# AdaLN-modulated Mamba blocks followed by a routed mixture of experts

A Trainium2 kernel in Tile, and a series of changes to it. Each change is traced through the code, then its result is given.

The kernel normalises and modulates each sequence, runs NL Mamba layers over it in chunks of Q = 128 tokens, and then sends the tokens through routed and shared experts. One loop over t software-pipelines the Mamba part: in each step every stage works on its own item, for example mix(t), gram(t + 1), transposes(t + 2) and project_out(t - 2). TensorE makes projections, transposes and chunk products in PSUM, Vector, Scalar and gpsimd do the elementwise work, and DMA broadcasts the decay rows through a DRAM tile. Pools with a fixed number of slots per tag hold the intermediates, and the framework derives every wait and every slot release from the order in which the code writes the stages.

## The inputs

The reference program's inputs, by name, type and shape:

~~~text
L0_attn_x: float32 [8, 512, 128]
L0_attn_W_in: float32 [4, 128, 776]
L0_attn_conv_w: float32 [4, 512, 4]
L0_attn_conv_b: float32 [4, 512]
L0_attn_dt_bias: float32 [4, 8]
L0_attn_A_log: float32 [4, 8]
L0_attn_D: float32 [4, 8]
L0_attn_gate_norm_w: float32 [4, 256]
L0_attn_W_out: float32 [4, 256, 128]
L0_attn_block_norm_w: float32 [4, 128]
L0_attn_final_norm_w: float32 [128]
L0_ffn_norm_weight: float32 [128]
L0_ffn_router_w: float32 [8, 128]
L0_ffn_sw1: float32 [128, 512]
L0_ffn_sb1: float32 [512]
L0_ffn_sw2: float32 [512, 128]
L0_ffn_sb2: float32 [128]
L0_ffn_ew1: float32 [8, 128, 512]
L0_ffn_eb1: float32 [8, 512]
L0_ffn_ew2: float32 [8, 512, 128]
L0_ffn_eb2: float32 [8, 128]
L0_c: float32 [8, 128]
L0_wmod: float32 [128, 768]
~~~

## The kernel

This version passes the check below. Parts that the changes do not touch are left out, as marked.

~~~python
from contextlib import ExitStack
import concourse.bass as bass
import concourse.tile as tile
from concourse import mybir
from concourse._compat import with_exitstack
from concourse.masks import make_identity
F32 = mybir.dt.float32
I32 = mybir.dt.int32
AF = mybir.ActivationFunctionType
ALU = mybir.AluOpType
AX = mybir.AxisListType
PSUM = bass.MemoryType.PSUM
P = 128
Q = 128
HD = 32
GROUP = 2
TT = 256
LEAD = 4
@with_exitstack
def adaln_mamba_moe(
    ctx: ExitStack,
    tc: tile.TileContext,
# ... lines 23 to 46 left out
):
    nc = tc.nc
    B, L, DM = x.shape
    NL, _, NPROJ = W_in.shape
    DI = W_out.shape[1]
    NH = D.shape[1]
    E, _, FH = ew1.shape
    NC = L // Q
    NB = DI // P
    NX = NB + 2
    KT = conv_w.shape[2]
    HB = P // HD
    FK = FH // P
    DT0 = NPROJ - NH
    E1 = E + 1
    T = B * L
    ER = T
    NT = (2 * T + E * (TT - 1)) // TT
    RW = DM + 2
    const = ctx.enter_context(tc.tile_pool(name="const", bufs=1))
    stay = ctx.enter_context(tc.tile_pool(name="stay", bufs=B // 2))
    small = ctx.enter_context(tc.tile_pool(name="small", bufs=4))
    norm = ctx.enter_context(tc.tile_pool(name="norm", bufs=4))
    cT = const.tile([P, B], F32, name="cT")
    wm = const.tile([P, 6 * DM], F32, name="wm")
    bw = const.tile([P, NL + 1], F32, name="bw")
    nw = bw[:, NL:]
    gw = const.tile([P, NL, NB], F32, name="gw")
    cw = const.tile([P, NL, NX, KT], F32, name="cw")
    cbias = const.tile([P, NL, NX], F32, name="cbias")
    dtb = const.tile([P, NL, NH], F32, name="dtb")
    negA = const.tile([P, NL, NH], F32, name="negA")
    Dch = const.tile([P, NL, NB], F32, name="Dch")
    fw = const.tile([P, DM], F32, name="fw")
# ... lines 81 to 87 left out
    ident = const.tile([P, P], F32, name="ident")
    make_identity(nc, ident)
    ones = const.tile([P, P], F32, name="ones")
    nc.gpsimd.memset(ones, 1.0)
    upto = const.tile([P, P], F32, name="upto")
# ... lines 93 to 95 left out
    unread = const.tile([P, DM], F32, name="unread")
    mhalf = const.tile([P, 2 * NC], F32, name="mhalf")
    nc.gpsimd.memset(mhalf, -0.5)
    sc = const.tile([P, B], F32, name="sc")
    nc.scalar.activation(sc, cT, AF.Silu)
    scb = const.tile([P, B, P], F32, name="scb")
# ... lines 102 to 122 left out
    def step(gen):
        return gen is not None and next(gen, gen) is not gen
    def finish(gen):
        while step(gen):
            pass
    def rsqrt(dst, src, scale, eps):
        nc.gpsimd.tensor_scalar(dst, src, scale, eps, ALU.mult, ALU.add)
        nc.gpsimd.tensor_tensor(dst, dst, mhalf[:, : dst.shape[1]], ALU.pow)
    def squares(ht, ss):
        for s in range(NC):
            nc.scalar.activation(unread, ht[:, s, :], AF.Square, accum_out=ss[:, s : s + 1])
    def layernorm_mod(xt, scale, shift, ht, name, on_pool):
        st = small.tile([P, NC, 6], F32, tag="st", name=f"st{name}")
        mv = small.tile([P, NC, 2], F32, tag="mv", name=f"mv{name}")
        rs = small.tile([P, NC], F32, tag="rs", name=f"rs{name}")
        off = small.tile([P, G2], F32, tag="poff", name=f"off{name}")[:, :NC]
        for s in range(NC):
            nc.vector.bn_stats(st[:, s, :], xt[:, s, :])
        for s in range(NC):
            nc.vector.bn_aggr(mv[:, s, :], st[:, s, :])
        yield
        rsqrt(rs, mv[:, :, 1], 1.0, 1e-5)
        if on_pool:
            eng = nc.gpsimd
            for s in range(NC):
                eng.tensor_scalar(
                    ht[:, s, :], xt[:, s, :], mv[:, s, 0:1], rs[:, s : s + 1], ALU.subtract, ALU.mult
                )
        else:
            eng = nc.vector
            nc.gpsimd.tensor_mul(off, mv[:, :, 0], rs)
            nc.gpsimd.tensor_scalar_mul(off, off, -1.0)
            yield
            for s in range(NC):
                nc.scalar.activation(
                    ht[:, s, :], xt[:, s, :], AF.Identity, bias=off[:, s : s + 1], scale=rs[:, s : s + 1]
                )
        yield
        eng.tensor_mul(ht, ht, scale.unsqueeze(1).to_broadcast([P, NC, DM]))
        eng.tensor_add(ht, ht, shift.unsqueeze(1).to_broadcast([P, NC, DM]))
        yield
    def rms_transposed(b, eps, wcol, name, bank, pool, rest=1, on_pool=False):
        ht = hs[b]
        ss = small.tile([P, NC], F32, tag="ss", name=f"ss{name}")
        squares(ht, ss)
        yield
        rs = small.tile([P, NC], F32, tag="rs", name=f"rr{name}")
        rsqrt(rs, ss, 1.0 / DM, eps)
        yield
        hn = norm.tile([P, NC, DM], F32, tag="hn", name=f"hn{name}")
        for s in range(NC):
            if on_pool:
                nc.gpsimd.tensor_scalar_mul(hn[:, s, :], ht[:, s, :], rs[:, s : s + 1])
            else:
                nc.scalar.activation(hn[:, s, :], ht[:, s, :], AF.Copy, scale=rs[:, s : s + 1])
        for _ in range(rest):
            yield
        pt = bank(f"pt{name}")
        for s in range(NC):
            nc.tensor.transpose(pt[:, s * P : (s + 1) * P], hn[:, s, :], ident)
        hT = pool.tile([P, L], F32, tag="hT", name=f"hT{name}")
        nc.scalar.activation(hT, pt[:, :L], AF.Copy, scale=wcol)
        hTs[b] = hT
    hTs, hp, xp, xs = {}, {}, {}, {}
    G2 = 2 * NC
    fp = ctx.enter_context(tc.tile_pool(name="fp", bufs=1))
    fx = ctx.enter_context(tc.tile_pool(name="fx", bufs=B // 2))
    frow = ctx.enter_context(tc.tile_pool(name="frow", bufs=2))
    f2 = ctx.enter_context(tc.tile_pool(name="f2", bufs=2))
    lists = ctx.enter_context(tc.tile_pool(name="lists", bufs=1, space=bass.MemoryType.DRAM))
    rwT = fp.tile([P, E], F32, name="rwT")
    b1 = fp.tile([P, E1, FK], F32, name="b1")
    b2 = fp.tile([P, DM], F32, name="b2")
    rank = fp.tile([P, E], F32, name="rank")
    below = fp.tile([P, P], F32, name="below")
    base = fp.tile([P, E], F32, name="base")
    tok = fp.tile([P, G2], F32, name="tok")
    blank = fp.tile([P, 2, RW], F32, name="blank")
    taken = [fp.tile([P, E], F32, name="taken0")]
    xg = lists.tile([E * ER + TT, RW], F32, name="xg")
    yg = lists.tile([2 * T + NT * TT, DM], F32, name="yg")
    mods = lists.tile([B, 4, DM], F32, name="mods")
    exact = dict(allow_small_or_imprecise_dtypes=True)
    nc.gpsimd.memset(taken[0], 0.0)
    nc.gpsimd.memset(blank, 0.0)
    nc.gpsimd.iota(blank[:, :, DM + 1], pattern=[[1, 2]], base=2 * T, channel_multiplier=2, **exact)
    def clear_lists():
        n = 2 * TT
        for k, r in enumerate(range(0, E * ER + TT, n)):
            n = min(n, E * ER + TT - r)
            nc.sync.dma_start(
                xg[r : r + n, :].rearrange("(n p s) w -> p n (s w)", p=P, s=2),
                blank.rearrange("p s w -> p (s w)").unsqueeze(1).to_broadcast([P, n // TT, 2 * RW]),
            )
            if k % 3 == 2 or k >= 36:
                yield
    def prepare_experts(pool):
# ... lines 220 to 222 left out
        mod, mag = (pool.tile([P, NH, Q], F32, tag="dV", name=n)[:, :4, :DM] for n in ("mod", "mag"))
# ... lines 224 to 252 left out
    def power(v, name, on_pool):
        n = v.shape[1]
        y = small.tile([P, G2], F32, tag="py", name=f"py{name}")[:, :n]
# ... lines 256 to 258 left out
        t = small.tile([P, G2], F32, tag="pt", name=f"pt{name}")[:, :n]
# ... lines 260 to 266 left out
    def mean_squares(h, eps, name, on_pool):
        n = h.shape[1]
        ss = small.tile([P, G2], F32, tag="pss", name=f"pss{name}")[:, :n]
        for j in range(n):
            nc.scalar.activation(unread, h[:, j, :], AF.Square, accum_out=ss[:, j : j + 1])
            if j % NC == NC - 1:
                yield
        v = small.tile([P, G2], F32, tag="pv", name=f"pv{name}")[:, :n]
        nc.vector.tensor_scalar(v, ss, 1.0 / DM, eps, ALU.mult, ALU.add)
        return power(v, name, on_pool)
    def rejoin(g):
# ... lines 278 to 281 left out
        for b in seqs:
            md.append(norm.tile([P, NC, DM], F32, tag="hn", name=f"md{b}"))
# ... lines 284 to 286 left out
        def both(k):
            for i, t in enumerate(parts):
                yield t, md[i][:, k, :].unsqueeze(1).to_broadcast([P, NC, DM])
# ... lines 290 to 303 left out
        mv = small.tile([P, G2, 2], F32, tag="pmv", name=f"mvF{g}")[:, :n]
        for i in range(len(seqs)):
            st = small.tile([P, NC, 6], F32, tag="st", name=f"stF{g}_{i}")
# ... lines 307 to 311 left out
        v = small.tile([P, G2], F32, tag="pv", name=f"pvL{g}")[:, :n]
# ... lines 313 to 316 left out
        off = small.tile([P, G2], F32, tag="poff", name=f"off{g}")[:, :n]
# ... lines 318 to 334 left out
        rows = [rowpools[-1].tile([P, G2, RW], F32, tag=f"row{c}", name=f"row{c}_{g}")[:, :n] for c in range(2)]
# ... lines 336 to 362 left out
        def t3(tag):
            return f2.tile([P, G2, E], F32, tag=tag, name=f"{tag}{g}")[:, :n]
        def t2(tag):
            return f2.tile([P, G2], F32, tag=tag, name=f"{tag}{g}")[:, :n]
        def wide(col):
            return col.unsqueeze(2).to_broadcast([P, n, E])
# ... lines 369 to 375 left out
        def first_largest(src, k):
            m, r, oh = t2(f"m{k}"), t2(f"r{k}"), t3(f"oh{k}")
            nc.vector.tensor_reduce(m, src, AX.X, ALU.max)
            nc.vector.tensor_tensor(oh, src, wide(m), ALU.is_equal)
            nc.vector.tensor_mul(oh, oh, rk)
            nc.vector.tensor_reduce(r, oh, AX.X, ALU.max)
            nc.vector.tensor_tensor(oh, oh, wide(r), ALU.is_equal)
            return m, oh
# ... lines 384 to 405 left out
        taken.append(fp.tile([P, E], F32, name=f"taken{g + 1}"))
# ... lines 407 to 417 left out
        for c, oh in enumerate((oh1, oh2)):
            nc.vector.tensor_mul(oh, oh, pos)
            ix = rowpools[-1].tile([P, G2], mybir.dt.uint32, tag=f"ix{c}", name=f"ix{c}_{g}")[:, :n]
# ... lines 421 to 425 left out
        yield
    def scatter(to, of, ix, group):
        i = nc.gpsimd.indirect_dma_start(
            out=to, out_offset=bass.IndirectOffsetOnAxis(ap=ix, axis=0), in_=of, in_offset=None
        )
        tc.declare_no_dep(i.ins, group=group, reason="the rows that they write are distinct")
        tc.add_to_no_dep_group(group, i.ins)
    front = ctx.enter_context(ExitStack())
    xbp = front.enter_context(tc.tile_pool(name="xbp", bufs=5, side="right"))
    psP = front.enter_context(tc.tile_pool(name="psP", bufs=3, space=PSUM))
    wip = front.enter_context(tc.tile_pool(name="wip", bufs=2, side="right"))
    def pbank(name):
        return psP.tile([P, 512], F32, tag="p", name=name)
    banks.append(pbank)
    accs, w12, late = {}, [], []
    def evacuate(fn, n):
        if fn is not None:
            late.append(fn)
        while len(late) > n:
            late.pop(0)()
    def shared():
        hds = {}
        def relu(hd, k, ph):
            nc.scalar.activation(hd[:, k, :], ph[:, :L], AF.Relu, bias=b1[:, E, k : k + 1])
        def keep(b, pe):
            accs[b] = hp[b // 2][:, b % 2]
            nc.scalar.copy(accs[b].rearrange("p s d -> p (s d)"), pe)
# ... lines 453 to 468 left out
        for b in range(B):
            while b not in routed:
                if hds:
                    evacuate(None, 0)
                    yield from second(b - 1)
                else:
                    yield
            hds[b] = hd = xbp.tile([P, NX, L], F32, tag="xbc", name=f"hds{b}")
            for k in range(FK):
                ph = pbank(f"phs{b}_{k}")
                nc.tensor.matmul(ph[:, :L], w12[0][:, k * P : (k + 1) * P], hTx[b], start=True, stop=True)
                evacuate(lambda hd=hd, k=k, ph=ph: relu(hd, k, ph), 2)
                yield
            if b - 1 in hds:
                yield from second(b - 1)
        evacuate(None, 0)
        yield from second(B - 1)
        evacuate(None, 0)
    serving = shared()
    def serve():
        nonlocal serving
        if not step(serving):
            serving = None
    with ExitStack() as actx:
        wp = actx.enter_context(tc.tile_pool(name="wp", bufs=2))
        htp = actx.enter_context(tc.tile_pool(name="htp", bufs=4))
        szp = actx.enter_context(tc.tile_pool(name="szp", bufs=4))
        grp = actx.enter_context(tc.tile_pool(name="grp", bufs=3))
        one = actx.enter_context(tc.tile_pool(name="one", bufs=1))
        wk = actx.enter_context(tc.tile_pool(name="wk", bufs=2))
        w3 = actx.enter_context(tc.tile_pool(name="w3", bufs=3))
        df = actx.enter_context(tc.tile_pool(name="df", bufs=6))
        rows = actx.enter_context(tc.tile_pool(name="rows", bufs=3, space=bass.MemoryType.DRAM))
        psX = actx.enter_context(tc.tile_pool(name="psX", bufs=1, space=PSUM))
        psG = actx.enter_context(tc.tile_pool(name="psG", bufs=1, space=PSUM))
        psY = actx.enter_context(tc.tile_pool(name="psY", bufs=2, space=PSUM))
        psO = actx.enter_context(tc.tile_pool(name="psO", bufs=1, space=PSUM))
        U = NL * B
        NI = U * NC
        n = NC * NH
        Wi, Wo, dg = {}, {}, {}
        hT, sz, xbc, px, pz = {}, {}, {}, {}, {}
        vs, us, rr, ww, dts, aa, pcs, cums, edec, dtd, crow, ecum = ({} for _ in range(12))
        dV, Ms, xTs, xds, xes, pg, py, st, gs, sqs, po = ({} for _ in range(11))
        def load_weights(l):
            Wi[l] = wip.tile([P, NPROJ], F32, tag="Wi", name=f"Wi{l}")
            nc.sync.dma_start(Wi[l], W_in[l])
            Wo[l] = wp.tile([P, NB, DM], F32, tag="Wo", name=f"Wo{l}")
            nc.sync.dma_start(Wo[l], W_out[l].rearrange("(k p) m -> p k m", p=P))
        def scale_weights(l):
            dg[l] = wp.tile([P, NB, P], F32, tag="dg", name=f"dg{l}")
            for k in range(NB):
                nc.gpsimd.tensor_scalar_mul(Wo[l][:, k, :], Wo[l][:, k, :], gw[:, l, k : k + 1])
                nc.gpsimd.tensor_scalar_mul(dg[l][:, k, :], ident, Dch[:, l, k : k + 1])
        def enter(b):
            if b % 2 == 0:
                xp[b // 2] = fx.tile([P, 2, NC, DM], F32, tag="x", name=f"x{b}")
                hp[b // 2] = stay.tile([P, 2, NC, DM], F32, tag="h", name=f"h{b}")
            xs[b] = xt = xp[b // 2][:, b % 2]
            nc.sync.dma_start(xt, x[b].rearrange("(s p) d -> p s d", p=P))
            yield
            pm = pbank(f"pmA{b}")
            nc.tensor.matmul(pm[:, : 2 * DM], scb[:, b, :], wm[:, : 2 * DM], start=True, stop=True)
            md = norm.tile([P, 2, DM], F32, tag="md", name=f"mdA{b}")
            nc.scalar.copy(md[:, 0, :], pm[:, :DM])
            nc.scalar.activation(md[:, 1, :], pm[:, DM : 2 * DM], AF.Copy, bias=1.0)
            hs[b] = ht = hp[b // 2][:, b % 2]
            idle = 0 < b < 5
            yield from layernorm_mod(xt, md[:, 1, :], md[:, 0, :], ht, f"A{b}", idle)
            yield from rms_transposed(b, 1e-5, bw[:, 0:1], f"A{b}", pbank, htp, on_pool=idle)
            hT[b] = hTs.pop(b)
        def renorm(u):
            l, b = divmod(u, B)
            yield from rms_transposed(b, 1e-5, bw[:, l + 1 : l + 2], f"_{u}", pbank, htp, NC - 2)
            hT[u + B] = hTs.pop(b)
        def project_x(v, k):
            l = v // B
            px[v, k] = pbank(f"px{v}_{k}")
            c0 = DI + k * P
            nc.tensor.matmul(px[v, k][:, :L], Wi[l][:, c0 : c0 + P], hT[v], start=True, stop=True)
        def project_z(v):
            l = v // B
            for k in range(NB):
                pz[v, k] = pbank(f"pz{v}_{k}")
                nc.tensor.matmul(pz[v, k][:, :L], Wi[l][:, k * P : (k + 1) * P], hT[v], start=True, stop=True)
        def conv_first(v, k):
            l = v // B
            if k == 0:
                xbc[v] = xbp.tile([P, NX, L], F32, tag="xbc", name=f"xbc{v}")
            nc.scalar.activation(
                xbc[v][:, k, :],
                px[v, k][:, :L],
                AF.Identity,
                bias=cbias[:, l, k : k + 1],
                scale=cw[:, l, k, KT - 1 : KT],
            )
        def conv_tap(v, k, d):
            l = v // B
            nc.vector.scalar_tensor_tensor(
                xbc[v][:, k, d:],
                px[v, k][:, : L - d],
                cw[:, l, k, KT - 1 - d : KT - d],
                xbc[v][:, k, d:],
                ALU.mult,
                ALU.add,
            )
        def silu(v):
            sz[v] = szp.tile([P, NB, L], F32, tag="sz", name=f"sz{v}")
            for k in range(NB):
                nc.scalar.activation(sz[v][:, k, :], pz.pop((v, k))[:, :L], AF.Silu)
            nc.scalar.activation(xbc[v], xbc[v], AF.Silu)
        def project_dt(v):
            l = v // B
            g, bi = divmod(v, GROUP)
            pp = pbank(f"pdt{v}")
            for s in range(NC):
                nc.tensor.matmul(
                    pp[:, s * NH : (s + 1) * NH], hT[v][:, s * P : (s + 1) * P], Wi[l][:, DT0:], start=True, stop=True
                )
            if bi == 0:
                vs[g] = grp.tile([P, GROUP, n], F32, tag="v", name=f"v{g}")
            nc.vector.tensor_add(
                vs[g][:, bi, :].rearrange("p (s h) -> p s h", h=NH),
                pp[:, :n].rearrange("p (s h) -> p s h", h=NH),
                dtb[:, l, :].unsqueeze(1).to_broadcast([P, NC, NH]),
            )
        def softplus_a(g):
            us[g] = u = one.tile([P, GROUP * n], F32, tag="u", name=f"u{g}")
            nc.scalar.activation(u, vs[g].rearrange("p g n -> p (g n)"), AF.Abs)
            nc.scalar.activation(u, u, AF.Exp, scale=-1.0)
        def softplus_b(g):
            m = GROUP * n
            u = us[g]
            q = pbank(f"spb{g}").rearrange("p (k m) -> p k m", m=m)
            rec = wk.tile([P, m], F32, tag="rec", name=f"rec{g}")
            rr[g] = r = one.tile([P, m], F32, tag="r", name=f"r{g}")
            ww[g] = w = one.tile([P, m], F32, tag="w", name=f"w{g}")
            nc.vector.tensor_scalar_add(q[:, 0, :], u, 2.0)
            nc.vector.reciprocal(rec, q[:, 0, :])
            nc.vector.tensor_scalar_mul(q[:, 1, :], u, 2.0)
            nc.vector.tensor_mul(r, q[:, 1, :], rec)
            nc.vector.tensor_mul(q[:, 2, :], q[:, 1, :], rec)
            nc.vector.scalar_tensor_tensor(w, q[:, 2, :], 0.25, r, ALU.mult, ALU.mult)
        def softplus_c(g):
            m = GROUP * n
            w = ww[g]
            u = pbank(f"spc{g}")[:, :m]
            nc.vector.tensor_scalar(u, w, 1.0 / 15, 1.0 / 13, ALU.mult, ALU.add)
            nc.vector.tensor_mul(u, u, w)
            for k in range(5, 2, -1):
                to = us[g] if k == 3 else u
                nc.vector.scalar_tensor_tensor(to, u, 1.0 / (2 * k + 1), w, ALU.add, ALU.mult)
        def softplus_d(g):
            l = g * GROUP // B
            m = GROUP * n
            r, w, v = rr.pop(g), ww.pop(g), vs.pop(g).rearrange("p g n -> p (g n)")
            u = pbank(f"spd{g}")[:, :m]
            nc.vector.tensor_scalar_add(u, us.pop(g), 1.0 / 5)
            nc.vector.tensor_mul(u, u, w)
            nc.vector.scalar_tensor_tensor(u, u, 1.0 / 3, w, ALU.add, ALU.mult)
            nc.vector.scalar_tensor_tensor(u, u, 1.0, r, ALU.add, ALU.mult)
            nc.vector.scalar_tensor_tensor(u, v, 0.0, u, ALU.max, ALU.add)
            aa[g] = grp.tile([P, m], F32, tag="a", name=f"a{g}")
            nc.vector.tensor_mul(
                aa[g].rearrange("p (s h) -> p s h", h=NH),
                u.rearrange("p (s h) -> p s h", h=NH),
                negA[:, l, :].unsqueeze(1).to_broadcast([P, GROUP * NC, NH]),
            )
            dts[g] = grp.tile([P, m], F32, tag="dt", name=f"dt{g}")
            nc.vector.tensor_copy(dts[g], u)
        def sums_a(g):
            m = GROUP * n
            a = aa.pop(g)
            pcs[g] = pc = pbank(f"pc{g}")
            nc.tensor.matmul(pc[:, :m], upto, a, start=True, stop=True)
            nc.tensor.matmul(pc[:, m : 2 * m], ones, a, start=True, stop=True)
            nc.tensor.matmul(pc[:m, 2 * m : 2 * m + Q], a, upto, start=True, stop=True)
        def sums_b(g):
            m = GROUP * n
            pc = pcs.pop(g)
            cums[g] = grp.tile([P, m], F32, tag="cum", name=f"cum{g}")
            nc.vector.tensor_copy(cums[g], pc[:, :m])
            edec[g] = ed = grp.tile([P, 2, m], F32, tag="edec", name=f"edec{g}")
            nc.vector.tensor_tensor(ed[:, 0, :], pc[:, m : 2 * m], cums[g], ALU.subtract)
            ct = wk.tile([P, 2, Q], F32, tag="ct", name=f"ct{g}")
# ... lines 654 to 657 left out
            crow[g] = rows.tile([2, m, Q], F32, tag="crow", name=f"crow{g}")
            nc.sync.dma_start(crow[g].rearrange("k n q -> n k q"), ct[:m])
            dtd[g] = grp.tile([P, m], F32, tag="dtd", name=f"dtd{g}")
            nc.gpsimd.tensor_mul(dtd[g], dts[g], ed[:, 0, :])
        def where(i):
            u, s = divmod(i, NC)
            g, bi = divmod(u, GROUP)
            return u, s, g, bi * n + s * NH
        def decay_rows(i):
            u, s, g, h0 = where(i)
            dV[i] = df.tile([P, NH, Q], F32, tag="dV", name=f"dV{i}")
            nc.sync.dma_start(dV[i], crow[g][0, h0 : h0 + NH, :].partition_broadcast(P))
            if s == 1:
                ecum[u] = wk.tile([P, NB, NC - 1, Q], F32, tag="ecum", name=f"ecum{u}")
                for k in range(NB):
                    for j in range(HB):
                        r0 = h0 + k * HB + j
                        nc.sync.dma_start(
                            ecum[u][j * HD : (j + 1) * HD, k],
                            crow[g][1, r0 : h0 + n - NH : NH, :].partition_broadcast(HD),
                        )
        def decay_diff(i):
            u, s, g, h0 = where(i)
            nc.gpsimd.tensor_tensor(
                dV[i], dV[i], cums[g][:, h0 : h0 + NH].unsqueeze(2).to_broadcast([P, NH, Q]), ALU.subtract
            )
        def decay_mask(i):
            nc.gpsimd.affine_select(
                out=dV[i],
                in_=dV[i],
                pattern=[[0, NH], [1, Q]],
                compare_op=ALU.is_ge,
                fill=-200.0,
                base=0,
                channel_multiplier=-1,
            )
        def decay_exp(i):
            nc.scalar.activation(dV[i], dV[i], AF.Exp)
        def item_slice(i):
            s = i % NC
            return slice(s * Q, (s + 1) * Q)
        def transposes(i):
            u, s, g, h0 = where(i)
            t = item_slice(i)
            w = DI if s == NC - 1 else DI + P
            pt = psX.tile([P, 512], F32, tag="x", name=f"ptx{i}")
            for k in range(w // P):
                nc.tensor.transpose(pt[:, k * P : (k + 1) * P], xbc[u][:, k, t], ident)
            xTs[i] = w3.tile([P, DI + P], F32, tag="xT", name=f"xT{i}")
            nc.scalar.copy(xTs[i][:, :w], pt[:, :w])
        def weigh(i):
            u, s, g, h0 = where(i)
            xv = xTs[i][:, :DI].rearrange("p (h d) -> p h d", d=HD)
            xds[i] = w3.tile([P, NH, HD], F32, tag="xd", name=f"xd{i}")
            nc.gpsimd.tensor_mul(xds[i], xv, dts[g][:, h0 : h0 + NH].unsqueeze(2).to_broadcast([P, NH, HD]))
            if s < NC - 1:
                xes[i] = wk.tile([P, NH, HD], F32, tag="xe", name=f"xe{i}")
                nc.gpsimd.tensor_mul(
                    xes[i], xv, dtd[g][:, h0 : h0 + NH].unsqueeze(2).to_broadcast([P, NH, HD])
                )
        def gram(i):
            u, s, g, h0 = where(i)
            t = item_slice(i)
            pg[i] = psG.tile([P, Q], F32, tag="g", name=f"pg{i}")
            nc.tensor.matmul(pg[i], xbc[u][:, NB, t], xbc[u][:, NB + 1, t], start=True, stop=True)
        def mix(i):
            Ms[i] = dV.pop(i)
            nc.vector.tensor_mul(Ms[i], Ms[i], pg.pop(i).unsqueeze(1).to_broadcast([P, NH, Q]))
        def state_out(i):
            u, s, g, h0 = where(i)
            t = item_slice(i)
            py[i] = psY.tile([P, 2 * NB, Q], F32, tag="y", name=f"py{i}")
            if s:
                for k in range(NB):
                    nc.tensor.matmul(
                        py[i][:, k, :],
                        st[i - 1][:, k * P : (k + 1) * P],
                        xbc[u][:, NB + 1, t],
                        start=(k == 0),
                        stop=True,
                        skip_group_check=True,
                    )
            if s < NC - 1:
                nc.tensor.matmul(
                    py[i][:, NB:, :],
                    xTs[i][:, DI:],
                    xes.pop(i).rearrange("p h d -> p (h d)"),
                    start=(s == 0),
                    stop=True,
                    skip_group_check=True,
                )
            xTs.pop(i)
        def state_decay(i):
            u, s, g, h0 = where(i)
            if s == NC - 1:
                return
            st[i] = wk.tile([P, DI], F32, tag="st", name=f"st{i}")
            if s:
                nc.gpsimd.tensor_mul(
                    st[i].rearrange("p (h d) -> p h d", d=HD),
                    st[i - 1].rearrange("p (h d) -> p h d", d=HD),
                    edec[g][:, 1, h0 : h0 + NH].unsqueeze(2).to_broadcast([P, NH, HD]),
                )
        def state_next(i):
            u, s, g, h0 = where(i)
            if s:
                nc.vector.tensor_mul(py[i][:, :NB, :], py[i][:, :NB, :], ecum[u][:, :, s - 1, :])
            if s == NC - 1:
                return
            new = py[i][:, NB:, :].rearrange("p k q -> p (k q)")
            if s == 0:
                nc.scalar.copy(st[i], new)
            else:
                nc.vector.tensor_add(st[i], st[i], new)
# ... lines 772 to 795 left out
        def gate(i):
            u, s, g, h0 = where(i)
            gs[i] = wk.tile([P, NB, Q], F32, tag="g", name=f"g{i}")
            nc.vector.tensor_mul(gs[i], py.pop(i)[:, :NB, :], sz[u][:, :, item_slice(i)])
        def square(i):
            sqs[i] = wk.tile([P, NB, Q], F32, tag="sq", name=f"sq{i}")
            nc.scalar.activation(sqs[i], gs[i], AF.Square)
        def project_out(i):
# ... lines 804 to 806 left out
            if c == 0:
                po[i // 2] = psO.tile([P, 512], F32, tag="o", name=f"po{i}")
# ... lines 809 to 817 left out
        def out_scale(i):
            if i % 2:
                rs = small.tile([P, 2], F32, tag="rg", name=f"rg{i}")
                nc.vector.tensor_scalar(rs, po[i // 2][:, 2 * DM : 2 * DM + 2], 1.0 / DI, 1e-5, ALU.mult, ALU.add)
                nc.gpsimd.tensor_tensor(rs, rs, mhalf[:, 0:2], ALU.pow)
                po[i // 2] = po[i // 2], rs
        def out_add(i):
            if i % 2:
                pp, rs = po.pop(i // 2)
                for c in range(2):
                    b, s = i // NC % B, i % NC - 1 + c
                    nc.vector.scalar_tensor_tensor(
                        hs[b][:, s, :], pp[:, c * DM : (c + 1) * DM], rs[:, c : c + 1], hs[b][:, s, :], ALU.mult, ALU.add
                    )
        def item(i):
            return 0 <= i < NI
        def unit(v):
            return 0 <= v < U
        def group_stages(p, stages):
            for stage, late in stages:
                q, r = divmod(p - late, NC)
                if r == 0 and unit(q) and q % GROUP == GROUP - 1:
                    stage(q // GROUP)
        actx.enter_context(tc.manual_schedule())
        gens = {}
        def step_pairs():
            for key in list(gens):
                if isinstance(key, tuple) and not step(gens[key]):
                    del gens[key]
        EARLY = 9
        for t in range(-NC * LEAD - EARLY, NI + 4):
# ... lines 849 to 852 left out
            if p == 0:
                gens["experts"] = prepare_experts(df)
            if p == 7 - EARLY:
                gens["lists"] = clear_lists()
            if t == NI - LEAD * NC + 2:
                for k, w in enumerate((sw1, sw2.rearrange("(k p) o -> p k o", p=P))):
                    w12.append(wip.tile([P, NPROJ], F32, tag="Wi", name=f"ws{k}")[:, :FH])
                    dst = w12[k] if k == 0 else w12[k].rearrange("p (k o) -> p k o", o=DM)
                    nc.sync.dma_start(dst, w)
            for g, seqs in enumerate(sets):
# ... lines 863 to 877 left out
            if item(t + 1):
                decay_exp(t + 1)
            if item(t):
                state_out(t)
            if item(t - 1):
                chunk_out(t - 1)
            if item(t):
                state_decay(t)
            if item(t + 1):
                weigh(t + 1)
            if drain and scatters and item(t + 2):
                scatter(*scatters.pop(0)[1:])
            vz, jz = divmod(p - 5, NC)
            if jz == 0 and unit(vz):
                silu(vz)
            if item(t):
                mix(t)
            if item(t - 3):
                out_add(t - 3)
            if item(t):
                state_next(t)
            if drain:
                step_pairs()
            if item(t - 1):
                gate(t - 1)
                square(t - 1)
            group_stages(p, ((sums_a, 7),))
            if item(t - 2):
                project_out(t - 2)
            if item(t + 2):
                transposes(t + 2)
            if item(t + 1):
                gram(t + 1)
            if item(t + 2):
                decay_diff(t + 2)
                decay_mask(t + 2)
            if unit(vc):
                conv_tap(vc, jc, 1)
            if item(t - 2):
                out_scale(t - 2)
            if unit(vc):
                conv_tap(vc, jc, 2)
                conv_tap(vc, jc, 3)
                px.pop((vc, jc))
            for key in list(gens):
                if not step(gens[key]):
                    del gens[key]
            if drain and routed:
# ... lines 926 to 934 left out
            if item(t + 4):
                decay_rows(t + 4)
    fc = ctx.enter_context(tc.tile_pool(name="fc", bufs=1))
    fh = ctx.enter_context(tc.tile_pool(name="fh", bufs=2))
    rowpools.append(ctx.enter_context(tc.tile_pool(name="frow2", bufs=2)))
    fw3 = ctx.enter_context(tc.tile_pool(name="fw3", bufs=4))
    psT = ctx.enter_context(tc.tile_pool(name="psT", bufs=2, space=PSUM))
    psD = ctx.enter_context(tc.tile_pool(name="psD", bufs=3, space=PSUM))
    banks.append(lambda name: psD.tile([P, 512], F32, tag="d", name=name))
    gbs = {}
    fgb = ctx.enter_context(tc.tile_pool(name="fgb", bufs=B))
    def fold(b):
        gbs[b] = fgb.tile([P, DM], F32, tag="gb", name=f"gb{b}")
        nc.sync.dma_start(gbs[b], mods[b, 3].partition_broadcast(P))
        yield
        nc.vector.tensor_add(accs[b], accs[b], b2.unsqueeze(1).to_broadcast([P, NC, DM]))
        yield
        nc.vector.tensor_mul(accs[b], accs[b], gbs[b].unsqueeze(1).to_broadcast([P, NC, DM]))
        yield
        nc.vector.tensor_add(xs[b], xs[b], accs[b])
    ahead = fc.tile([P, E, ER // TT], F32, name="ahead")
    nc.gpsimd.iota(ahead, pattern=[[0, E], [TT, ER // TT]], base=0, channel_multiplier=0, **exact)
    tiles = fc.tile([P, NT, E], F32, name="tiles")
    nc.gpsimd.iota(tiles, pattern=[[1, NT], [0, E]], base=0, channel_multiplier=0, **exact)
    tab = {}
    def tables():
        pn = banks[-1]("pn")
        nc.tensor.matmul(pn[:, :E], ones, taken[-1], start=True, stop=True)
        full = fc.tile([P, E, ER // TT], F32, name="full")
        nc.vector.tensor_tensor(
            full, pn[:, :E].unsqueeze(2).to_broadcast([P, E, ER // TT]), ahead, ALU.is_gt
        )
        c = fc.tile([P, E], F32, name="c")
        nc.vector.tensor_reduce(c, full, AX.X, ALU.add)
        ends = fc.tile([P, E], F32, name="ends")
        nc.vector.tensor_copy(ends, c)
        for e in range(1, E):
            nc.vector.tensor_add(ends[:, e : e + 1], ends[:, e - 1 : e], c[:, e : e + 1])
        starts = fc.tile([P, E], F32, name="starts")
        nc.vector.tensor_sub(starts, ends, c)
        def wide(v):
            return v.unsqueeze(1).to_broadcast([P, NT, E])
        mine, past = (fc.tile([P, NT, E], F32, name=n) for n in ("mine", "past"))
# ... lines 978 to 980 left out
        at, ex, row = (fc.tile([P, NT], F32, name=n) for n in ("at", "ex", "row"))
# ... lines 982 to 988 left out
        tab["to"] = to = fc.tile([P, 2, NT], mybir.dt.int32, name="to")
# ... lines 990 to 992 left out
        tab["b1"] = bs = fc.tile([P, NT, FK], F32, name="bs")
# ... lines 994 to 998 left out
    def fetch(j):
# ... lines 1000 to 1002 left out
        w1x[j] = fw3.tile([P, FH], F32, tag="w1", name=f"w1_{j}")
        nc.sync.dma_start(w1x[j], ew1[bass.ds(e, 1)].rearrange("o d h -> d (o h)"))
        w2x[j] = fw3.tile([P, FK, DM], F32, tag="w2", name=f"w2_{j}")
        nc.sync.dma_start(w2x[j], ew2[bass.ds(e, 1)].rearrange("o (k p) d -> p (o k) d", p=P))
        b2x[j] = fw3.tile([P, DM], F32, tag="b2", name=f"b2_{j}")
        nc.sync.dma_start(b2x[j], eb2[bass.ds(e, 1)].rearrange("o d -> (o d)").partition_broadcast(P))
        def rest():
            rows_in[j] = fw3.tile([P, 2, RW], F32, tag="rows", name=f"rows{j}")
            nc.sync.dma_start(rows_in[j], xg[bass.ds(r, TT), :].rearrange("(p s) w -> p s w", s=2))
        return rest
    def turn(j):
        pt = psT.tile([P, 2, P], F32, tag="t", name=f"pt{j}")
        for s in range(2):
            nc.tensor.transpose(pt[:, s, :], rows_in[j][:, s, :DM], ident)
        xts[j] = fh.tile([P, TT], F32, tag="xt", name=f"xt{j}")
        nc.scalar.activation(xts[j], pt.rearrange("p s t -> p (s t)"), AF.Copy, scale=nw)
    def hidden(j):
        hds[j] = hd = fh.tile([P, FK, TT], F32, tag="hd", name=f"hd{j}")
# ... lines 1021 to 1032 left out
    def combine(j):
# ... lines 1034 to 1040 left out
        ix = fh.tile([P, 2], mybir.dt.uint32, tag="ix", name=f"ix_{j}")
        own = fh.tile([P, 2], F32, tag="own", name=f"own{j}")
        nc.vector.tensor_scalar(own, rows[:, :, DM + 1], float(2 * T), float(j * TT), ALU.is_ge, ALU.mult)
        nc.vector.tensor_add(ix, own, rows[:, :, DM + 1])
        y = fh.tile([P, 2, DM], F32, tag="y", name=f"y{j}")
# ... lines 1046 to 1050 left out
    with tc.manual_schedule(engines={*tc.nc.engines} - {mybir.EngineType.Pool}):
# ... lines 1052 to 1089 left out
        for b in range(B):
            both = xbp.tile([P, NX, L], F32, tag="xbc", name=f"y{b}") if b % 2 == 0 else both
# ... lines 1092 to 1108 left out
_INS = [
# ... lines 1110 to 1133 left out
def kernel(**inputs):
# ... lines 1135 to 1141 left out
    for name in _INS:
        a = _np.ascontiguousarray(inputs[name])
        arrays[f"in_{name}_dram"] = a
        args.append(
            nc.dram_tensor(f"in_{name}_dram", a.shape, _mybir.dt.from_np(a.dtype), kind="ExternalInput").ap()
        )
    shape = inputs["L0_attn_x"].shape
    args.append(nc.dram_tensor("out_0_dram", shape, _mybir.dt.float32, kind="ExternalOutput").ap())
# ... lines 1150 to 1154 left out
~~~

## The check

Each version is built for the chip and then run in the instruction-level simulator with its race detector on. The run must end, and the outputs must be finite and agree with the reference within bounds. A version can fail by a data race (a PSUM bank conflict among them), a semaphore race, a deadlock, NaN or inf, wrong values, a read of memory that it has not written, or a refusal by the build. The simulator fills memory that was never written with NaN and refuses most reads of bytes that still belong to an earlier tile. Tile gives a tile its slot at its first write; tiles of one tag take their slots in the order in which the code first writes them, while other ready work may be reordered; a deadlock over slots is found when the kernel is built.

## Change 1, to the kernel above

~~~diff
--- before.py
+++ after.py
@@ -603,21 +603,17 @@
             rec = wk.tile([P, m], F32, tag="rec", name=f"rec{g}")
             rr[g] = r = one.tile([P, m], F32, tag="r", name=f"r{g}")
             ww[g] = w = one.tile([P, m], F32, tag="w", name=f"w{g}")
-            nc.vector.tensor_scalar_add(q[:, 0, :], u, 2.0)
-            nc.vector.reciprocal(rec, q[:, 0, :])
-            nc.vector.tensor_scalar_mul(q[:, 1, :], u, 2.0)
-            nc.vector.tensor_mul(r, q[:, 1, :], rec)
-            nc.vector.tensor_mul(q[:, 2, :], q[:, 1, :], rec)
-            nc.vector.scalar_tensor_tensor(w, q[:, 2, :], 0.25, r, ALU.mult, ALU.mult)
+            nc.gpsimd.tensor_scalar_add(rec, u, 2.0)
+            nc.vector.reciprocal(rec, rec)
+            nc.gpsimd.tensor_mul(r, u, rec)
+            nc.gpsimd.tensor_mul(w, r, r)
         def softplus_c(g):
-            m = GROUP * n
-            w = ww[g]
-            u = pbank(f"spc{g}")[:, :m]
-            nc.vector.tensor_scalar(u, w, 1.0 / 15, 1.0 / 13, ALU.mult, ALU.add)
-            nc.vector.tensor_mul(u, u, w)
+            u, w = us[g], ww[g]
+            nc.gpsimd.tensor_scalar(u, w, 2.0 / 15, 2.0 / 13, ALU.mult, ALU.add)
+            nc.gpsimd.tensor_mul(u, u, w)
             for k in range(5, 2, -1):
-                to = us[g] if k == 3 else u
-                nc.vector.scalar_tensor_tensor(to, u, 1.0 / (2 * k + 1), w, ALU.add, ALU.mult)
+                nc.gpsimd.tensor_scalar_add(u, u, 2.0 / (2 * k + 1))
+                nc.gpsimd.tensor_mul(u, u, w)
         def softplus_d(g):
             l = g * GROUP // B
             m = GROUP * n
~~~

The change moves most of softplus_b and softplus_c from Vector and PSUM scratch to gpsimd and SBUF tiles, with a rescaled r and doubled series coefficients, and leaves softplus_d as printed. Two things are to be checked: whether r and us[g] reach softplus_d at the scale its constants assume, and whether us[g] is overwritten in softplus_c only after softplus_b has read it.

Let z = u / (u + 2). Then log(1 + u) is 2z(1 + w/3 + w²/5 + w³/7 + …) with w = z². The replaced lines made r = 2z and w = 0.25 · 2z · 2z. Now `nc.gpsimd.tensor_mul(r, u, rec)` makes r = z, `nc.gpsimd.tensor_mul(w, r, r)` makes w = z², and softplus_c leaves us[g] = 2(w/7 + w²/9 + …).

softplus_d still adds `1.0 / 5`, `1.0 / 3` and `1.0`, and then multiplies by r. It forms z(1 + w/3 + w²/5 + 2w³/7 + …), so every term through w² has half its weight. At v = 0, u is 1, z is 1/3 and w is 1/9: the result is 0.347 where log 2 is 0.693.

softplus_b reads us[g] for rec and for r, w is made from r, and the first write to u in softplus_c reads w. That chain keeps the overwrite behind both reads. The scale alone decides: aa[g] and dts[g] both take the shrunken log term, so decays and chunk weights are wrong in every sequence.

Verdict: it gives wrong values.

Result: the version gave wrong values.

~~~text
output 0 (8, 512, 128): relative error 8.222e-02 (under 2e-2 is asked for); farthest at (5, 173, 109): -0.4967668056488037 for -1.2900538444519043
~~~

## Change 2, to the kernel above

~~~diff
--- before.py
+++ after.py
@@ -500,14 +500,13 @@
         df = actx.enter_context(tc.tile_pool(name="df", bufs=6))
         rows = actx.enter_context(tc.tile_pool(name="rows", bufs=3, space=bass.MemoryType.DRAM))
         psX = actx.enter_context(tc.tile_pool(name="psX", bufs=1, space=PSUM))
-        psG = actx.enter_context(tc.tile_pool(name="psG", bufs=1, space=PSUM))
         psY = actx.enter_context(tc.tile_pool(name="psY", bufs=2, space=PSUM))
-        psO = actx.enter_context(tc.tile_pool(name="psO", bufs=1, space=PSUM))
+        psO = actx.enter_context(tc.tile_pool(name="psO", bufs=2, space=PSUM))
         U = NL * B
         NI = U * NC
         n = NC * NH
         Wi, Wo, dg = {}, {}, {}
-        hT, sz, xbc, px, pz = {}, {}, {}, {}, {}
+        hT, sz, xbc, px, px3, pz = {}, {}, {}, {}, {}, {}
         vs, us, rr, ww, dts, aa, pcs, cums, edec, dtd, crow, ecum = ({} for _ in range(12))
         dV, Ms, xTs, xds, xes, pg, py, st, gs, sqs, po = ({} for _ in range(11))
         def load_weights(l):
@@ -599,43 +598,38 @@
         def softplus_b(g):
             m = GROUP * n
             u = us[g]
-            q = pbank(f"spb{g}").rearrange("p (k m) -> p k m", m=m)
             rec = wk.tile([P, m], F32, tag="rec", name=f"rec{g}")
             rr[g] = r = one.tile([P, m], F32, tag="r", name=f"r{g}")
             ww[g] = w = one.tile([P, m], F32, tag="w", name=f"w{g}")
-            nc.vector.tensor_scalar_add(q[:, 0, :], u, 2.0)
-            nc.vector.reciprocal(rec, q[:, 0, :])
-            nc.vector.tensor_scalar_mul(q[:, 1, :], u, 2.0)
-            nc.vector.tensor_mul(r, q[:, 1, :], rec)
-            nc.vector.tensor_mul(q[:, 2, :], q[:, 1, :], rec)
-            nc.vector.scalar_tensor_tensor(w, q[:, 2, :], 0.25, r, ALU.mult, ALU.mult)
+            nc.gpsimd.tensor_scalar_add(rec, u, 2.0)
+            nc.vector.reciprocal(rec, rec)
+            nc.gpsimd.tensor_mul(r, u, rec)
+            nc.gpsimd.tensor_mul(w, r, r)
         def softplus_c(g):
-            m = GROUP * n
-            w = ww[g]
-            u = pbank(f"spc{g}")[:, :m]
-            nc.vector.tensor_scalar(u, w, 1.0 / 15, 1.0 / 13, ALU.mult, ALU.add)
-            nc.vector.tensor_mul(u, u, w)
+            u, w = us[g], ww[g]
+            nc.gpsimd.tensor_scalar(u, w, 2.0 / 15, 2.0 / 13, ALU.mult, ALU.add)
+            nc.gpsimd.tensor_mul(u, u, w)
             for k in range(5, 2, -1):
-                to = us[g] if k == 3 else u
-                nc.vector.scalar_tensor_tensor(to, u, 1.0 / (2 * k + 1), w, ALU.add, ALU.mult)
+                nc.gpsimd.tensor_scalar_add(u, u, 2.0 / (2 * k + 1))
+                nc.gpsimd.tensor_mul(u, u, w)
         def softplus_d(g):
             l = g * GROUP // B
             m = GROUP * n
-            r, w, v = rr.pop(g), ww.pop(g), vs.pop(g).rearrange("p g n -> p (g n)")
-            u = pbank(f"spd{g}")[:, :m]
-            nc.vector.tensor_scalar_add(u, us.pop(g), 1.0 / 5)
-            nc.vector.tensor_mul(u, u, w)
-            nc.vector.scalar_tensor_tensor(u, u, 1.0 / 3, w, ALU.add, ALU.mult)
-            nc.vector.scalar_tensor_tensor(u, u, 1.0, r, ALU.add, ALU.mult)
-            nc.vector.scalar_tensor_tensor(u, v, 0.0, u, ALU.max, ALU.add)
+            u, r, w, v = us.pop(g), rr.pop(g), ww.pop(g), vs.pop(g).rearrange("p g n -> p (g n)")
+            for k in range(2, 0, -1):
+                nc.gpsimd.tensor_scalar_add(u, u, 2.0 / (2 * k + 1))
+                nc.gpsimd.tensor_mul(u, u, w)
+            nc.gpsimd.tensor_scalar_add(u, u, 2.0)
+            nc.gpsimd.tensor_mul(u, u, r)
+            nc.gpsimd.tensor_scalar_max(v, v, 0.0)
+            dts[g] = grp.tile([P, m], F32, tag="dt", name=f"dt{g}")
+            nc.gpsimd.tensor_add(dts[g], v, u)
             aa[g] = grp.tile([P, m], F32, tag="a", name=f"a{g}")
-            nc.vector.tensor_mul(
+            nc.gpsimd.tensor_mul(
                 aa[g].rearrange("p (s h) -> p s h", h=NH),
-                u.rearrange("p (s h) -> p s h", h=NH),
+                dts[g].rearrange("p (s h) -> p s h", h=NH),
                 negA[:, l, :].unsqueeze(1).to_broadcast([P, GROUP * NC, NH]),
             )
-            dts[g] = grp.tile([P, m], F32, tag="dt", name=f"dt{g}")
-            nc.vector.tensor_copy(dts[g], u)
         def sums_a(g):
             m = GROUP * n
             a = aa.pop(g)
@@ -696,11 +690,15 @@
         def item_slice(i):
             s = i % NC
             return slice(s * Q, (s + 1) * Q)
+        def ptx(i):
+            if i not in px3:
+                px3[i] = psX.tile([P, 512], F32, tag="x", name=f"ptx{i}")
+            return px3[i]
         def transposes(i):
             u, s, g, h0 = where(i)
             t = item_slice(i)
             w = DI if s == NC - 1 else DI + P
-            pt = psX.tile([P, 512], F32, tag="x", name=f"ptx{i}")
+            pt = ptx(i)
             for k in range(w // P):
                 nc.tensor.transpose(pt[:, k * P : (k + 1) * P], xbc[u][:, k, t], ident)
             xTs[i] = w3.tile([P, DI + P], F32, tag="xT", name=f"xT{i}")
@@ -718,7 +716,8 @@
         def gram(i):
             u, s, g, h0 = where(i)
             t = item_slice(i)
-            pg[i] = psG.tile([P, Q], F32, tag="g", name=f"pg{i}")
+            pg[i] = ptx(i + 1)[:, DI + P :]
+            px3.pop(i + 1)
             nc.tensor.matmul(pg[i], xbc[u][:, NB, t], xbc[u][:, NB + 1, t], start=True, stop=True)
         def mix(i):
             Ms[i] = dV.pop(i)
~~~

The change moves most of the softplus chain to gpsimd with rescaled coefficients, drops psG, places each gram in the last columns of the next item's ptx bank, and gives psO two buffers. Two things are to be checked: whether mix(i) reads pg[i] before transposes(i + 2) needs psX's single slot, and whether the new scales of r and us[g] still give the same dts[g].

gram(i) is issued in step i - 1, after transposes(i + 1), and `ptx(i + 1)` returns the tile that those transposes wrote. That tile has two readers: the scalar copy into xTs[i + 1], written before gram(i), and mix(i) on Vector. The next psX tile is first written by transposes(i + 2) in step i, where `mix(t)` stands before `transposes(t + 2)`. Both reads are ahead of the write that needs the slot, so waits point only backwards. gram's start=True matmul clears written bits, not the transposed data beside it, and each product here is complete. The banks are psP 3, psX 1, psY 2 and psO 2, eight in all.

With z = u / (u + 2), r is now z and w is z². softplus_c leaves 2(w/7 + … + w⁵/15). softplus_d adds 2/5 and 2/3, each followed by a multiply by w, then adds 2 and multiplies by r: 2z(1 + w/3 + … + w⁷/15), the same log(1 + u). dts[g] is max(v, 0) plus that, and aa[g] multiplies dts[g] by negA. The Trainium skill's page "PSUM — Partial Sum Buffer" bars GpSimd from PSUM; every operand here is an SBUF tile.

Verdict: it passes the check.

Result: the version passed the check.

## Change 3, to the kernel above

~~~diff
--- before.py
+++ after.py
@@ -500,14 +500,13 @@
         df = actx.enter_context(tc.tile_pool(name="df", bufs=6))
         rows = actx.enter_context(tc.tile_pool(name="rows", bufs=3, space=bass.MemoryType.DRAM))
         psX = actx.enter_context(tc.tile_pool(name="psX", bufs=1, space=PSUM))
-        psG = actx.enter_context(tc.tile_pool(name="psG", bufs=1, space=PSUM))
         psY = actx.enter_context(tc.tile_pool(name="psY", bufs=2, space=PSUM))
-        psO = actx.enter_context(tc.tile_pool(name="psO", bufs=1, space=PSUM))
+        psO = actx.enter_context(tc.tile_pool(name="psO", bufs=2, space=PSUM))
         U = NL * B
         NI = U * NC
         n = NC * NH
         Wi, Wo, dg = {}, {}, {}
-        hT, sz, xbc, px, pz = {}, {}, {}, {}, {}
+        hT, sz, xbc, px, px3, pz = {}, {}, {}, {}, {}, {}
         vs, us, rr, ww, dts, aa, pcs, cums, edec, dtd, crow, ecum = ({} for _ in range(12))
         dV, Ms, xTs, xds, xes, pg, py, st, gs, sqs, po = ({} for _ in range(11))
         def load_weights(l):
@@ -696,11 +695,15 @@
         def item_slice(i):
             s = i % NC
             return slice(s * Q, (s + 1) * Q)
+        def ptx(i):
+            if i not in px3:
+                px3[i] = psX.tile([P, 512], F32, tag="x", name=f"ptx{i}")
+            return px3[i]
         def transposes(i):
             u, s, g, h0 = where(i)
             t = item_slice(i)
             w = DI if s == NC - 1 else DI + P
-            pt = psX.tile([P, 512], F32, tag="x", name=f"ptx{i}")
+            pt = ptx(i)
             for k in range(w // P):
                 nc.tensor.transpose(pt[:, k * P : (k + 1) * P], xbc[u][:, k, t], ident)
             xTs[i] = w3.tile([P, DI + P], F32, tag="xT", name=f"xT{i}")
@@ -718,7 +721,8 @@
         def gram(i):
             u, s, g, h0 = where(i)
             t = item_slice(i)
-            pg[i] = psG.tile([P, Q], F32, tag="g", name=f"pg{i}")
+            pg[i] = ptx(i + 1)[:, DI + P :]
+            px3.pop(i + 1)
             nc.tensor.matmul(pg[i], xbc[u][:, NB, t], xbc[u][:, NB + 1, t], start=True, stop=True)
         def mix(i):
             Ms[i] = dV.pop(i)
~~~

The change drops psG, lets gram write into the last columns of the next item's ptx tile, and gives psO two buffers. Two things are to be checked: whether mix(i) reads pg[i] before transposes(i + 2) needs psX's single slot, and whether gram's start=True matmul leaves the transposed columns of the shared bank intact for the copy into xTs.

In step t the code writes `mix(t)`, later `transposes(t + 2)`, then `gram(t + 1)`. The tile of item i + 1 therefore takes its transposes, the scalar copy into xTs[i + 1] and the gram of item i, all in step i - 1. mix(i) reads pg[i] on Vector in step i, ahead of transposes(i + 2), the next first write of tag "x". Both readers precede the writer that needs the slot, and no wait points forward. For the last item `ptx(NI)` finds nothing in px3 and makes a tile of which only the gram columns are written and read.

py's `[P, 2 * NB, Q]` fills a 512-column bank with NB = 2, so DI + P is 384 and gram gets the remaining 128 columns. The Trainium skill's page "PSUM — Partial Sum Buffer" says that a first matmul clears the bank's written bits and leaves the data outside its own output. Each transpose and each gram is a complete product, so no sum relies on those bits, and the copy is ordered before gram in any case. psO's second buffer takes psG's bank: 3 + 1 + 2 + 2 = 8.

Verdict: it passes the check.

Result: the version passed the check.

## Change 4, on top of change 2

~~~diff
--- before.py
+++ after.py
@@ -161,7 +161,7 @@
         eng.tensor_mul(ht, ht, scale.unsqueeze(1).to_broadcast([P, NC, DM]))
         eng.tensor_add(ht, ht, shift.unsqueeze(1).to_broadcast([P, NC, DM]))
         yield
-    def rms_transposed(b, eps, wcol, name, bank, pool, rest=1, on_pool=False):
+    def rms_transposed(b, eps, wcol, name, bank, pool, rest=1):
         ht = hs[b]
         ss = small.tile([P, NC], F32, tag="ss", name=f"ss{name}")
         squares(ht, ss)
@@ -170,11 +170,7 @@
         rsqrt(rs, ss, 1.0 / DM, eps)
         yield
         hn = norm.tile([P, NC, DM], F32, tag="hn", name=f"hn{name}")
-        for s in range(NC):
-            if on_pool:
-                nc.gpsimd.tensor_scalar_mul(hn[:, s, :], ht[:, s, :], rs[:, s : s + 1])
-            else:
-                nc.scalar.activation(hn[:, s, :], ht[:, s, :], AF.Copy, scale=rs[:, s : s + 1])
+        nc.gpsimd.tensor_mul(hn, ht, rs.unsqueeze(2).to_broadcast([P, NC, DM]))
         for _ in range(rest):
             yield
         pt = bank(f"pt{name}")
@@ -497,18 +493,19 @@
         one = actx.enter_context(tc.tile_pool(name="one", bufs=1))
         wk = actx.enter_context(tc.tile_pool(name="wk", bufs=2))
         w3 = actx.enter_context(tc.tile_pool(name="w3", bufs=3))
-        df = actx.enter_context(tc.tile_pool(name="df", bufs=6))
+        df = actx.enter_context(tc.tile_pool(name="df", bufs=5))
         rows = actx.enter_context(tc.tile_pool(name="rows", bufs=3, space=bass.MemoryType.DRAM))
         psX = actx.enter_context(tc.tile_pool(name="psX", bufs=1, space=PSUM))
+        psG = actx.enter_context(tc.tile_pool(name="psG", bufs=1, space=PSUM))
         psY = actx.enter_context(tc.tile_pool(name="psY", bufs=2, space=PSUM))
-        psO = actx.enter_context(tc.tile_pool(name="psO", bufs=2, space=PSUM))
+        psO = actx.enter_context(tc.tile_pool(name="psO", bufs=1, space=PSUM))
         U = NL * B
         NI = U * NC
         n = NC * NH
         Wi, Wo, dg = {}, {}, {}
-        hT, sz, xbc, px, px3, pz = {}, {}, {}, {}, {}, {}
+        hT, sz, xbc, px, pz = {}, {}, {}, {}, {}
         vs, us, rr, ww, dts, aa, pcs, cums, edec, dtd, crow, ecum = ({} for _ in range(12))
-        dV, Ms, xTs, xds, xes, pg, py, st, gs, sqs, po = ({} for _ in range(11))
+        dV, Ms, xTs, xds, xes, pg, gm, py, st, gs, sqs, po = ({} for _ in range(12))
         def load_weights(l):
             Wi[l] = wip.tile([P, NPROJ], F32, tag="Wi", name=f"Wi{l}")
             nc.sync.dma_start(Wi[l], W_in[l])
@@ -534,7 +531,7 @@
             hs[b] = ht = hp[b // 2][:, b % 2]
             idle = 0 < b < 5
             yield from layernorm_mod(xt, md[:, 1, :], md[:, 0, :], ht, f"A{b}", idle)
-            yield from rms_transposed(b, 1e-5, bw[:, 0:1], f"A{b}", pbank, htp, on_pool=idle)
+            yield from rms_transposed(b, 1e-5, bw[:, 0:1], f"A{b}", pbank, htp)
             hT[b] = hTs.pop(b)
         def renorm(u):
             l, b = divmod(u, B)
@@ -675,30 +672,16 @@
             nc.gpsimd.tensor_tensor(
                 dV[i], dV[i], cums[g][:, h0 : h0 + NH].unsqueeze(2).to_broadcast([P, NH, Q]), ALU.subtract
             )
-        def decay_mask(i):
-            nc.gpsimd.affine_select(
-                out=dV[i],
-                in_=dV[i],
-                pattern=[[0, NH], [1, Q]],
-                compare_op=ALU.is_ge,
-                fill=-200.0,
-                base=0,
-                channel_multiplier=-1,
-            )
         def decay_exp(i):
             nc.scalar.activation(dV[i], dV[i], AF.Exp)
         def item_slice(i):
             s = i % NC
             return slice(s * Q, (s + 1) * Q)
-        def ptx(i):
-            if i not in px3:
-                px3[i] = psX.tile([P, 512], F32, tag="x", name=f"ptx{i}")
-            return px3[i]
         def transposes(i):
             u, s, g, h0 = where(i)
             t = item_slice(i)
             w = DI if s == NC - 1 else DI + P
-            pt = ptx(i)
+            pt = psX.tile([P, 512], F32, tag="x", name=f"ptx{i}")
             for k in range(w // P):
                 nc.tensor.transpose(pt[:, k * P : (k + 1) * P], xbc[u][:, k, t], ident)
             xTs[i] = w3.tile([P, DI + P], F32, tag="xT", name=f"xT{i}")
@@ -716,12 +699,16 @@
         def gram(i):
             u, s, g, h0 = where(i)
             t = item_slice(i)
-            pg[i] = ptx(i + 1)[:, DI + P :]
-            px3.pop(i + 1)
+            pg[i] = psG.tile([P, Q], F32, tag="g", name=f"pg{i}")
             nc.tensor.matmul(pg[i], xbc[u][:, NB, t], xbc[u][:, NB + 1, t], start=True, stop=True)
+        def gram_mask(i):
+            gm[i] = wk.tile([P, Q], F32, tag="gm", name=f"gm{i}")
+            nc.vector.tensor_mul(gm[i], pg.pop(i), upto)
         def mix(i):
             Ms[i] = dV.pop(i)
-            nc.vector.tensor_mul(Ms[i], Ms[i], pg.pop(i).unsqueeze(1).to_broadcast([P, NH, Q]))
+            nc.vector.scalar_tensor_tensor(
+                Ms[i], Ms[i], 1.0, gm.pop(i).unsqueeze(1).to_broadcast([P, NH, Q]), ALU.min, ALU.mult
+            )
         def state_out(i):
             u, s, g, h0 = where(i)
             t = item_slice(i)
@@ -874,6 +861,8 @@
                 gens[(p + EARLY) // NC] = enter((p + EARLY) // NC)
             if t % NC == 3 and unit(t // NC - 1) and t // NC - 1 + B < U:
                 gens[t // NC - 1 + B] = renorm(t // NC - 1)
+            if item(t + 3):
+                decay_rows(t + 3)
             if item(t + 1):
                 decay_exp(t + 1)
             if item(t):
@@ -909,11 +898,12 @@
                 gram(t + 1)
             if item(t + 2):
                 decay_diff(t + 2)
-                decay_mask(t + 2)
             if unit(vc):
                 conv_tap(vc, jc, 1)
             if item(t - 2):
                 out_scale(t - 2)
+            if item(t + 1):
+                gram_mask(t + 1)
             if unit(vc):
                 conv_tap(vc, jc, 2)
                 conv_tap(vc, jc, 3)
@@ -931,8 +921,6 @@
                 conv_first(v, j)
             if j == 0 and unit(v - 1):
                 project_z(v - 1)
-            if item(t + 4):
-                decay_rows(t + 4)
     fc = ctx.enter_context(tc.tile_pool(name="fc", bufs=1))
     fh = ctx.enter_context(tc.tile_pool(name="fh", bufs=2))
     rowpools.append(ctx.enter_context(tc.tile_pool(name="frow2", bufs=2)))
~~~

The change restores psG, replaces decay_mask with gram_mask and a clamp in mix, moves hn to one gpsimd multiply, issues decay_rows(t + 3) early in the step, and cuts df to five buffers. Two things are to be checked: whether upto and ALU.min leave exact zeros where decay_mask did, even if decay_exp overflows, and whether five dV slots cover all live tiles.

gram_mask multiplies `pg.pop(i)` by upto, and mix takes `ALU.min` of Ms[i] and 1.0 before its multiply. Where q < p, upto holds 0, so even inf ends as min(inf, 1.0) * 0 = 0. Among the items, step t writes dV[t + 3] while Ms[t - 1] and dV[t] to dV[t + 2] are held: five tiles in five slots.

What decides lies earlier, in `nc.scalar.activation(dV[i], dV[i], AF.Exp)`. decay_diff(i) leaves the running sum at q minus the running sum at p. The removed affine_select put -200.0 wherever q - p < 0. Those entries now keep minus the sum of a over q + 1 to p. a is dts times negA, a decay, so they are positive and gather up to 127 terms.

fp32 exp is inf above 88.7, which a mean |a| of 0.7 passes in the far corner. decay_exp(i) runs in step i - 1, the clamp only in step i, so inf is written into dV[i] and the check fails there. By the arithmetic alone, mix would still turn those entries into 0.

Verdict: it produces NaN or inf.

Result: the version produced NaN or inf.

~~~text
NonfiniteError: dt.float32@dV0_653_set:[[1024, 128], [1, 1024]]_acted has 5395 nonfinite elements, 4.116058349609375%
~~~

## Change 5, on top of change 3

~~~diff
--- before.py
+++ after.py
@@ -703,7 +703,7 @@
             u, s, g, h0 = where(i)
             t = item_slice(i)
             w = DI if s == NC - 1 else DI + P
-            pt = ptx(i)
+            pt = psX.tile([P, 512], F32, tag="x", name=f"ptx{i}")
             for k in range(w // P):
                 nc.tensor.transpose(pt[:, k * P : (k + 1) * P], xbc[u][:, k, t], ident)
             xTs[i] = w3.tile([P, DI + P], F32, tag="xT", name=f"xT{i}")
~~~

The change makes transposes allocate its own psX tile instead of calling ptx, while gram still calls ptx(i + 1). Two things are to be checked: whether the transposes tile and the gram tile can take turns in psX's single slot without a cycle of waits, and whether the build accepts two tiles that both carry the name ptx{i}.

transposes(i) no longer enters its tile in px3, and gram pops whatever `ptx(i + 1)` enters, so every gram makes a fresh tile. Tag "x" then sees two first writes per step: the transposes of item t + 2, then the gram of item t + 1. The transposes tile is read by `nc.scalar.copy(xTs[i][:, :w], pt[:, :w])`, written inside transposes and so ahead of gram(t + 1). The gram tile is read by mix(t + 1) in the next step, ahead of transposes(t + 3). The order is transposes, copy, gram, mix, transposes. Each tile's only reader stands before the next writer of the slot, so every wait is on earlier code and no circle can form. mix reads only the columns from DI + P on, which its gram has written.

Both tiles of item i are called ptx{i}. Slots are shared by `tag="x"`; the name is a label. The kernel repeats a label elsewhere: xbp's tile is f"y{b}" and the tile in combine is f"y{j}", equal at index 0 though in two pools, and both are accepted.

Verdict: it passes the check.

Result: the version passed the check.

## Change 6, on top of change 3

~~~diff
--- before.py
+++ after.py
@@ -500,8 +500,9 @@
         df = actx.enter_context(tc.tile_pool(name="df", bufs=6))
         rows = actx.enter_context(tc.tile_pool(name="rows", bufs=3, space=bass.MemoryType.DRAM))
         psX = actx.enter_context(tc.tile_pool(name="psX", bufs=1, space=PSUM))
+        psG = actx.enter_context(tc.tile_pool(name="psG", bufs=1, space=PSUM))
         psY = actx.enter_context(tc.tile_pool(name="psY", bufs=2, space=PSUM))
-        psO = actx.enter_context(tc.tile_pool(name="psO", bufs=2, space=PSUM))
+        psO = actx.enter_context(tc.tile_pool(name="psO", bufs=1, space=PSUM))
         U = NL * B
         NI = U * NC
         n = NC * NH
~~~

The change declares the psG pool again, with no tile taken from it, and returns psO from two buffers to one. Two things are to be checked: whether out_add has read each po tile before project_out first writes the next one in psO's single slot, and whether the PSUM pools, psG included, fit in the eight banks.

The items 2j and 2j + 1 share po[j], since project_out, out_scale and out_add all index `po[i // 2]`. project_out runs for them in steps 2j + 2 and 2j + 3. out_scale(2j + 1) reads the tile in step 2j + 3, after the second project_out. out_add(2j + 1) pops it and makes the last reads on Vector in step 2j + 4. The next pair starts with project_out(2j + 2), also in step 2j + 4, and there `out_add(t - 3)` stands before `project_out(t - 2)`. The first write of the next po tile waits only for reads already written. out_add itself needs rs, whose pow gpsimd received one step earlier. One slot therefore passes from pair to pair without a circle.

The version it starts from used psP 3, psX 1, psY 2 and psO 2, eight banks. Now psP 3, psX 1, psY 2 and psO 1 make seven, and psG counts at most one more, so the total is at most eight. gram still takes its columns through ptx, so no tile is ever asked of psG.

Verdict: it passes the check.

Result: the version passed the check.
